# A change to a kernel

A Trainium2 kernel in raw Bass. Each change is traced through the code before it is run; then its result is given, and at the end why.

## The inputs

The reference program's inputs, by name, type and shape:

~~~text
x: float32 [3125, 64]
src: int32 [100000]
dst: int32 [100000]
edge_attr_64: float32 [100000, 64]
L0_gnn_Wq: float32 [64, 256]
L0_gnn_Wk: float32 [64, 256]
L0_gnn_Wv: float32 [64, 256]
L0_gnn_Wo: float32 [256, 64]
L0_gnn_gamma: float32 [64]
L0_gnn_beta: float32 [64]
L1_gnn_W0: float32 [3, 64, 64]
L1_gnn_b0: float32 [64]
L1_gnn_W1: float32 [3, 64, 64]
L1_gnn_b1: float32 [64]
L2_gnn_W1: float32 [64, 128]
L2_gnn_b1: float32 [128]
L2_gnn_ln_g: float32 [128]
L2_gnn_ln_b: float32 [128]
L2_gnn_W2: float32 [128, 64]
L2_gnn_b2: float32 [64]
L2_gnn_eps: float32 [1]
L3_gnn_fc_w: float32 [64, 64]
L3_gnn_attn_w: float32 [1, 128]
~~~

## The kernel

This version passes the check below. Parts that the changes do not touch are left out, as marked.

~~~python
from contextlib import ExitStack
import numpy as np
import concourse.bass as bass
import concourse.mybir as mybir
F32 = mybir.dt.float32
BF16 = mybir.dt.bfloat16
I32 = mybir.dt.int32
I16 = mybir.dt.int16
ALU = mybir.AluOpType
ACT = mybir.ActivationFunctionType
AX = mybir.AxisListType
P = 128
# ... lines 13 to 16 left out
NB = -(-N // P)
NP = NB * P
# ... lines 19 to 23 left out
W = 40
# ... lines 25 to 30 left out
Q = 4
# ... lines 32 to 41 left out
C2 = 40
CE = E // C2
TC = CE // TP
HALF = TC // 2
# ... lines 46 to 80 left out
class Own:
    def __init__(self, eng, sem, base=0):
        self.eng, self.sem, self.base, self.n = eng, sem, base, 0
    def did(self, ins):
        ins.then_inc(self.sem, 1)
        self.n += 1
        return self.n
    def settle(self, step=None):
        self.eng.wait_ge(self.sem, self.base + (step or self.n))
# ... lines 90 to 110 left out
def front(nc, I, S, sb, sem):
# ... lines 112 to 127 left out
    X, tmp = (take(NB * D).rearrange(blocks, b=NB) for _ in range(2))
# ... lines 129 to 131 left out
    srcT, dstT, cutT = (take(TB * TP, I32).rearrange(tilerows, c=TB) for _ in range(3))
    fields = [take(TB * TP).rearrange(tilerows, c=TB) for _ in range(4)]
    end_of_fields, at[0] = at[0], here
    rank, main, over_, xa, xb, t1 = (take(K)[0:TP, :] for _ in range(6))
# ... lines 136 to 144 left out
    src, dst, hiI, cbI = (take(K, I32)[0:TP, :] for _ in range(4))
# ... lines 146 to 179 left out
    q = {n: sem("f_" + n) for n in (
# ... lines 181 to 186 left out
    S.clears = 1 + NB
    upto = lambda b: LATE + b * (C2 - LATE) // NB
    with nc.Block() as block:
        @block.sync
        def _(sp):
            sp.dma_start(src.rearrange("p (c t) -> p c t", t=TC), I["src"].rearrange("(c p t) -> p c t", p=TP, t=TC)).then_inc(q["src"], 16)
            sp.wait_ge(q["pads"], 3)
            for raw, to, done in ((I["src"], srcT, q["srcT"]), (I["dst"], dstT, q["dstT"])):
                cut = (TB - 1) * P * TP
                sp.dma_start(to[:, 0:TB - 1, :], raw[0:cut].rearrange("(c r e) -> r c e", r=P, e=TP)).then_inc(done, 16)
                sp.dma_start(to[0:TL, TB - 1, :], raw[cut:E].rearrange("(r e) -> r e", e=TP)).then_inc(done, 16)
# ... lines 198 to 213 left out
        def _(g):
# ... lines 215 to 253 left out
        def _(v):
# ... lines 255 to 266 left out
            own.did(v.tensor_copy(S.identb[:, :], S.ident[:, :]))
# ... lines 268 to 424 left out
        def _(act):
            def clear(c0, c1):
                act.dma_start(S.sorted[c0 * SLOTS:c1 * SLOTS, :].rearrange("(c p r) w -> p c (r w)", p=P, r=SLOTS // P),
                              zrow.unsqueeze(1).to_broadcast([P, c1 - c0, ZL])).then_inc(S.cleared, 16)
            act.wait_ge(q["zero"], 1)
            for n, k in enumerate((2, 4, 3, 0)):
                act.wait_ge(q["turned"], n + 1)
                for c0, c1, bank in ((0, 4, 4), (4, TB, 5)):
                    g0, g1 = c0 * P // T, min(c1 * P // T, G)
                    to = edges[0:TP, g0:g1, k, :] if k != 4 else edges.bitcast(I32)[0:TP, g0:g1, k, :]
                    act.copy(to, S.bank[bank + 2 * (n % 2)][0:TP, 0:(g1 - g0) * T].rearrange("p (g t) -> p g t", t=T)).then_inc(q["brought"], 1)
# ... lines 436 to 449 left out
            def kept(b0, b1):
                act.wait_ge(q["rt"], b1)
                for half in range(2):
                    for k in range(2):
                        act.dma_start(S.rt[half * D:(half + 1) * D, k:H:2, PAD + b0 * P:PAD + b1 * P],
# ... lines 455 to 479 left out
        def _(pe):
# ... lines 481 to 562 left out
def bring_half(nc, I, S, sp, c, hf):
    part = slice(hf * HALF, (hf + 1) * HALF)
    by_edge = "(p t) f -> p t f"
    sp.dma_start(S.load[0:TP, hf, :, 0:D], I["edge_attr_64"][bass.ds(c * CE, CE), :].rearrange(by_edge, t=TC)[:, part, :]
                 ).then_inc(S.landed[hf], 16)
    with nc.allow_non_contiguous_dma(reason="two node numbers behind each row of features"):
        sp.dma_start(S.load[0:TP, hf, :, D:D + 2], S.pairs[bass.ds(c * CE, CE), :].rearrange(by_edge, t=TC)[:, part, :]
                     ).then_inc(S.landed[hf], 16)
    sp.dma_start(S.to[:, hf, :], S.pos[:, bass.ds(c * TC + hf * HALF, HALF)]).then_inc(S.landed[hf], 16)
def attend(nc, I, S, sb, sem):
# ... lines 573 to 591 left out
    q = {n: sem("a_" + n) for n in (
        "rwin0", "rwin1", "zero", "spot_free",
        "lo", "squares", "lo_free", "hot", "hot_free", "turned", "moved", "scores", "scores_free", "soft", "expo", "ao", "ao_free", "carrier",
        "edges_free", "counted", "count_free", "u", "u_free", "zeros", "proj", "proj_free", "own")}
    landed, got = ([sem(f"a_{n}{s}") for s in range(Q)] for n in ("edges", "got"))
    STEPS = 8
    half = NB * NP // 2
    third1, third2 = 32000, 64000
    SEEN = OFF[-1] + SUB
# ... lines 601 to 607 left out
    with nc.Block() as block:
        @block.sync
        def _(sp):
            n = quads_of(sp)
            def begin(i, s):
                g = sp.value_load(S.items[bass.ds(i, 1), 0:1], min_val=0, max_val=G - 1)
                sp.wait_ge(q["spot_free"], i + 1)
                sp.dma_start(spot[:, s, :], S.items[bass.ds(i, 1), :].to_broadcast([P, 2])).then_inc(landed[s], 16)
                sp.wait_ge(q["lo"], i + 1)
                sp.wait_ge(q["edges_free"], i + 1)
                sp.dma_start(edges[0:TP, s, :, :], S.edges[:, bass.ds(g, 1)].rearrange("p g k t -> p (g k) t")).then_inc(landed[s], 16)
            with sp.Fori(0, n) as j:
# ... lines 620 to 624 left out
            sp.dma_start(S.sorted[bass.ds(r + OVB, P), :], S.zrow[0:ROW].unsqueeze(0).to_broadcast([P, ROW])).then_inc(S.tail, 16)
            sp.wait_ge(S.padded, 1)
            for hf in range(2):
                bring_half(nc, I, S, sp, 0, hf)
        @block.gpsimd
        def _(g):
            g.memset(S.load[:, :, :, :], 0.0).then_inc(S.padded, 1)
# ... lines 632 to 636 left out
            g.memset(S.Apad[:, third2:2 * half].bitcast(F32), 0.0).then_inc(q["zero"], 1)
            with g.Fori(0, quads_of(g)) as j:
                for s in range(Q):
                    i = j * Q + s
                    g.wait_ge(landed[s], j * 32 + 32)
                    g.wait_ge(q["ao_free"], i + 1)
                    g.sem_inc(q["carrier"], 1)
                    for t in range(T):
                        g.indirect_dma_start(out=hsrc[:, s, t, :], out_offset=None, in_=S.h0[:, :],
                                             in_offset=bass.IndirectOffsetOnAxis(ap=edges.bitcast(I32)[:, s, 4, t:t + 1], axis=0)
                                             ).then_inc(got[s], 16)
        @block.vector
        def _(v):
# ... lines 650 to 659 left out
            v.memset(S.Apad[:, 2 * half:2 * half + PAD], 0.0).then_inc(q["zero"], 1)
            v.wait_ge(q["zero"], 5)
            def place(own, s, seen):
                v.wait_ge(landed[s], seen)
# ... lines 664 to 666 left out
            with v.Fori(0, quads_of(v)) as j:
                for s in range(Q):
# ... lines 669 to 674 left out
                    def add_counts(k):
                        w = W // 2 if k == 0 else SEEN - W // 2
                        part = S.Apad[:, 0:NB * NP].rearrange("p (b n) -> p b n", b=NB)[:, :, bass.ds(b + k * (W // 2), w)]
# ... lines 678 to 714 left out
                    if odd:
                        v.wait_ge(q["proj"], pair + 2)
                        own.step(v.tensor_tensor(S.hpw[:, bass.ds(before, SEEN)], S.hpw[:, bass.ds(before, SEEN)],
                                                 S.ps[0:D, 3584:3584 + SEEN], ALU.add))
                        v.tensor_tensor(S.hpw[:, bass.ds(b0, SEEN)], S.hpw[:, bass.ds(b0, SEEN)],
# ... lines 720 to 724 left out
            v.tensor_tensor(S.hpw[:, bass.ds(b, SEEN)], S.hpw[:, bass.ds(b, SEEN)], S.ps[0:D, 3584:3584 + SEEN], ALU.add)
        @block.scalar
        def _(act):
# ... lines 728 to 738 left out
            def window(s, seen):
                act.wait_ge(landed[s], seen)
                act.sem_inc(q["carrier"], 1)
                b = act.value_load(spot[0:1, s, 1:2], min_val=0, max_val=LASTB)
                act.dma_start(rwin[:, s % 2, :, :], S.rt[:, :, bass.ds(b, W)]).then_inc(q[f"rwin{s % 2}"], 16)
            def rows(n, s, seen):
                act.wait_ge(landed[s], seen)
# ... lines 746 to 753 left out
            with act.Fori(0, quads_of(act)) as j:
# ... lines 755 to 769 left out
        def _(pe):
# ... lines 771 to 787 left out
            def project(pair, c):
                pe.wait_ge(q["u_free"], pair * 2 + c + 1)
                pe.wait_ge(q["proj_free"], pair + 1)
                pe.sem_inc(q["carrier"], 1)
                to = S.ps[0:D, 3584:3584 + c * W].rearrange("d (s w) -> d s w", s=c)[:, :, 0:SEEN]
                for h in range(H):
                    mm = pe.matmul(to, S.Mo[:, h * D:(h + 1) * D], U[:, 0:c, h * W:h * W + SEEN],
# ... lines 795 to 804 left out
            with pe.Fori(0, n) as j:
# ... lines 806 to 834 left out
                    pe.sem_inc(q["lo_free"], 1)
                    pe.sem_inc(q["counted"], 1)
                    if odd:
                        project(pair, 2)
            weigh(n * Q, Q - 1)
            project(n * (Q // 2), 1)
def split3(nc, own, src, parts):
    v = nc.vector
    own.step(v.tensor_copy(parts[:, :, 0, :], src))
    own.step(v.tensor_tensor(src, src, parts[:, :, 0, :], ALU.subtract))
    own.step(v.tensor_copy(parts[:, :, 1, :], src))
    own.step(v.tensor_tensor(parts[:, :, 2, :], src, parts[:, :, 1, :], ALU.subtract))
TAKE = 2
AHEAD = 2
def take_back(S, sp, r, rows):
    counts = S.A.rearrange("p (b k n) -> p b k n", b=NB, k=2)
    sp.dma_start(counts[:, r:r + rows], S.counts[r:r + rows].rearrange("b k p n -> p b k n")).then_inc(S.back[r // TAKE], 16)
def spread(nc, I, S, sb, sem):
    f3 = [P, NB, D]
    flat = "p b f -> p (b f)"
    work = sb("w_work", [P, 6784], F32)
    view = lambda a, b: work[:, a:b]
    T0, T1, X = (view(k * NB * D, (k + 1) * NB * D).rearrange("p (b f) -> p b f", f=D) for k in range(3))
    T2 = X
    XT = view(5600, 5600 + 2 * P)[0:D, :].rearrange("p (s c) -> p s c", s=2)
    turnedY = view(5856, 5856 + 5 * D).rearrange("p (m f) -> p m f", m=5)
    fresh = view(6176, 6176 + 5 * D).rearrange("p (m f) -> p m f", m=5)
    offdiag = view(6176, 6176 + P // 2).bitcast(BF16)
    pieces = (S.R[:, 0:NB * SP3 * D // 2].bitcast(BF16), view(3200, 3200 + NB * SP3 * D // 2).bitcast(BF16))
    parts = S.R[:, 0:NB * SP3 * D // 2].bitcast(BF16).rearrange("p (b s f) -> p b s f", b=NB, s=SP3)
    dinv = sb("t_dinv", [P, 3, NB], F32)
    eps = sb("t_eps", [P, 1], F32)
    diag = view(5600, 5600 + P)
    L = S.L
    st = sb("t_st", [P, 4, NB], F32)[:, :, :]
    deg = sb("t_deg", [P, 4, NB], F32)
    gam = sb("t_gam", [P, 2, D], F32)
    ones = sb("t_ones", [P, 1], BF16)
    red = sb("c_red", [P, 2, D], F32)
    Wc = sb("c_w", [D, 2, 3, D], F32)
    bias = sb("c_b", [P, 2, D], F32)
    zeros = sb("c_zeros", [P, SP3 * D], BF16)
    UN = 5
    assert NB % UN == 0
    load, to = S.load, S.to
    GROUPS = ((0, 7), (7, 13), (13, 19), (19, NB))
    GN = len(GROUPS)
    GB = max(z - a for a, z in GROUPS)
    WIDE = GB * P
    size = lambda n: GROUPS[n % GN][1] - GROUPS[n % GN][0]
    cols_of = lambda n: slice(*GROUPS[n % GN])
    es = view(0, 2 * NB * ROW).rearrange("p (s b c) -> p s b c", s=2, b=NB)
    msg = view(4000, 4000 + 2 * GB * D).rearrange("p (s b f) -> p s b f", s=2, b=GB)
    lo = view(4896, 4896 + WIDE).bitcast(BF16).rearrange("p (s b w) -> p s b w", s=2, b=GB)
    ohg = view(5792, 5792 + SP3 * D // 2).bitcast(BF16)
    oslo = view(5888, 5888 + NB).bitcast(BF16)[:, 0:NB]
    ramp1 = view(5920, 5920 + P)
    ramp1b = view(6048, 6048 + P // 2).bitcast(BF16)
    hi128 = view(6112, 6112 + NB)
    ge0, ok = (view(6140 + 2 * NB * k, 6140 + 2 * NB * (k + 1)).rearrange("p (s b) -> p s b", s=2) for k in range(2))
    slo = view(6240, 6240 + NB).bitcast(BF16).rearrange("p (s b) -> p s b", s=2)
    oes = view(6700, 6700 + ROW)
    omsg = view(6444, 6444 + D)
    spot = view(6510, 6514).bitcast(I32).rearrange("p (s c) -> p s c", s=2)
    oidx = view(6514, 6518).bitcast(I32)
    ohT = S.R[:, 0:WIDE].bitcast(BF16).rearrange("p (s w) -> p s w", s=2)
    hw = S.R[:, 896:896 + SP3 * D].bitcast(BF16).rearrange("p (s k f) -> p s k f", s=2, k=SP3)
    dl = S.R[:, 1088:1088 + NB].bitcast(BF16).rearrange("p (s b) -> p s b", s=2)
    rampI = view(6522, 6522 + P).bitcast(I32)
    hiI = view(6650, 6650 + NB).bitcast(I32)
    left = S.R[:, 1116:1116 + 2 * GB * D].rearrange("p (s b f) -> p s b f", s=2, b=GB)
    low = S.R[:, 1116 + 2 * GB * D:1116 + 3 * GB * D].bitcast(BF16).rearrange("p (s b f) -> p s b f", s=2, b=GB)
    upper = lambda t: t.bitcast(BF16).rearrange("p s b (f u) -> p s b f u", u=2)[:, :, :, :, 1]
    mp = (upper(msg), upper(left), low)
    omp = view(6340, 6340 + SP3 * D // 2).bitcast(BF16).rearrange("p (d f) -> p d f", d=SP3)
    pidx = S.R[:, 1114:1116]
    pidxI = view(6675, 6676).bitcast(I32)
    q = {n: sem("t_" + n) for n in (
        "x", "h", "gam", "own", "pair", "back_v", "back_a", "hpt", "hpt_free", "one", "var", "root", "turned",
        "rdeg", "rootd", "store", "stored", "var2", "root2", "pads", "all", "row", "rowc")}
# ... lines 915 to 921 stand in the diff
    spans = [S.bank[k][:, 0:WIDE // 2].bitcast(BF16) for k in range(2)]
    assert 5 * 2 * NB + 25 <= 6444 and 1116 + GB * SP3 * D <= 2460 and 4896 + WIDE <= 5792
    groups = [(i, j, min(4, i - j)) for i in range(1, NB) for j in range(0, i, 4)]
    KEPT = (0, 2, 5, 10, 15, 20, NB)
    kept = [sem(f"t_kept{k}") for k in range(len(KEPT) - 1)]
# ... lines 927 to 933 stand in the diff
    ACC = 2048
    acc = S.ps[:, ACC:ACC + NB * D].rearrange("p (b f) -> p b f", f=D)
    def block_at(r, c):
        return S.A[:, r * NP + c * P:r * NP + (c + 1) * P]
    def pairs_of(eng):
        return eng.value_load(S.ovn[0:1, 6:7], min_val=1, max_val=-(-(C2 * MAXWIN2 + 1) // 2))
    def rest_of(eng):
        return eng.value_load(S.ovn[0:1, 1:2], min_val=1, max_val=-(-E // P))
    with nc.Block() as block:
# ... lines 943 to 958 stand in the diff
            for c in range(FEW):
                both(c)
            sp.wait_ge(q["pads"], 1)
            sp.dma_start(X[:, 0:NB - 1, :], I["x"][0:(NB - 1) * P, :].rearrange("(b p) f -> p b f", p=P)).then_inc(q["x"], 16)
            sp.dma_start(X[0:LAST, NB - 1, :], I["x"][(NB - 1) * P:N, :]).then_inc(q["x"], 16)
            sp.dma_start(gam[:, 0, :], I["L0_gnn_gamma"].unsqueeze(0).to_broadcast([P, D])).then_inc(q["gam"], 16)
            sp.dma_start(gam[:, 1, :], I["L0_gnn_beta"].unsqueeze(0).to_broadcast([P, D])).then_inc(q["gam"], 16)
            for k, (w, b) in enumerate(((I["L1_gnn_W0"], I["L1_gnn_b0"]), (I["L1_gnn_W1"], I["L1_gnn_b1"]))):
                sp.dma_start(Wc[:, k, :, :], w.rearrange("k i o -> i k o")).then_inc(qc["w"], 16)
                sp.dma_start(bias[:, k, :], b.unsqueeze(0).to_broadcast([P, D])).then_inc(qc["w"], 16)
            sp.dma_start(eps[:, :], I["L2_gnn_eps"].unsqueeze(0).to_broadcast([P, 1])).then_inc(q["gam"], 16)
            with sp.Fori(FEW, AFTER) as c:
                both(c)
            sp.wait_ge(q["turned"], 1)
            sp.dma_start(L.W1[0:D, :], I["L2_gnn_W1"]).then_inc(qc["tail"], 16)
            sp.dma_start(L.W1[D:D + 1, :], I["L2_gnn_b1"].unsqueeze(0)).then_inc(qc["tail"], 16)
            sp.dma_start(L.W2, I["L2_gnn_W2"]).then_inc(qc["tail"], 16)
            sp.dma_start(L.b2, I["L2_gnn_b2"].unsqueeze(0).to_broadcast([P, D])).then_inc(qc["tail"], 16)
            sp.dma_start(L.fc, I["L3_gnn_fc_w"]).then_inc(qc["tail"], 16)
            with nc.allow_non_contiguous_dma(reason="three columns of up to 128 values, once"):
                sp.dma_start(L.att, I["L3_gnn_attn_w"].rearrange("o (k c) -> c (o k)", k=2)).then_inc(qc["tail"], 16)
                sp.dma_start(L.g, I["L2_gnn_ln_g"].unsqueeze(1)).then_inc(qc["tail"], 16)
                sp.dma_start(L.b, I["L2_gnn_ln_b"].unsqueeze(1)).then_inc(qc["tail"], 16)
# ... lines 982 to 988 stand in the diff
            with sp.Fori(0, rest) as k:
                sp.wait_ge(qm["o_free"], k + 1)
                sp.dma_start(oes, S.sorted[bass.ds(k * P + OVB, P), :]).then_inc(qm["oes"], 16)
            sp.wait_ge(qm["ohg"], rest * 16)
            sp.wait_ge(props[3]["prod"], NB)
            for r in range(AHEAD):
                take_back(S, sp, r * TAKE, TAKE)
        @block.gpsimd
        def _(g):
            nc.clear_and_free_semaphores(S.done)
            g.iota(rampI, pattern=[[1, P]], base=1, channel_multiplier=0).then_inc(qm["consti"], 1)
            g.iota(hiI, pattern=[[P, NB]], base=0, channel_multiplier=0).then_inc(qm["consti"], 1)
            g.iota(pidxI, pattern=[[0, 1]], base=0, channel_multiplier=1).then_inc(qm["consti"], 1)
            g.wait_ge(S.tail, 16)
            with g.Fori(0, C2) as c:
                for hf in range(2):
                    g.wait_ge(S.landed[hf], c * 48 + 48)
                    g.sem_inc(qr["carrier"], 1)
                    for t in range(HALF):
# ... lines 1008 to 1015 stand in the diff
                g.wait_ge(qm["oes"], k * 16 + 16)
                g.sem_inc(qr["carrier"], 1)
                g.tensor_scalar(oidx[:, 0:1], oes[:, D + 1:D + 2], -1.0, 0.0, ALU.add, ALU.max).then_inc(qm["oidx"], 1)
                g.wait_ge(qm["oidx"], k + 1)
                g.sem_inc(qr["carrier"], 1)
                g.indirect_dma_start(out=ohg, out_offset=None, in_=S.h3.rearrange("n s f -> n (s f)"),
                                     in_offset=bass.IndirectOffsetOnAxis(ap=oidx[:, 0:1], axis=0)).then_inc(qm["ohg"], 16)
        @block.tensor
        def _(pe):
            def turn_sums(g):
                if g >= 2:
                    pe.wait_ge(q["hpt_free"], g - 1)
                for b in range(8 * g, min(8 * g + 8, NB)):
                    mm = pe.transpose(S.ps[:, 3072 + 512 * (g % 2) + D * (b % 8):3072 + 512 * (g % 2) + D * (b % 8) + D],
                                      S.hpT[:, b * P:(b + 1) * P], S.ident[0:D, 0:D])
                mm.then_inc(q["hpt"], 1)
            turn_sums(0)
            turn_sums(1)
            pe.wait_ge(kept[0], 16)
            for n, (i, j, c) in enumerate(groups):
                if n == 52:
                    turn_sums(2)
                    turn_sums(3)
                if j == 0 and i in KEPT:
                    pe.wait_ge(kept[KEPT.index(i)], 16)
                if n >= 3:
# ... lines 1042 to 1048 stand in the diff
            pe.wait_ge(q["back_v"], len(groups))
            pe.wait_ge(q["back_a"], len(groups))
            for n in range(7):
                for b in range(4 * n, min(4 * n + 4, NB)):
                    if b % 4 == 0 and n >= 6:
                        pe.wait_ge(q["one"], n - 5)
                    mm = pe.matmul(S.bank[n % 6][:, (b % 4) * P:(b % 4 + 1) * P], S.A[:, b * (NP + P):b * (NP + P) + P],
                                   S.identb[:, :], start=True, stop=True)
                mm.then_inc(q["all"], 1)
            pe.wait_ge(q["one"], 7)
            for n in range(7):
                w = min(512, NP - 512 * n)
                if n == 6:
                    pe.wait_ge(q["rowc"], 1)
# ... lines 1063 to 1068 stand in the diff
                mm = pe.transpose(S.bank[7][:, b:b + 1], S.hpT[0:1, b * P:(b + 1) * P], S.ident[0:1, 0:1])
            mm.then_inc(q["turned"], 1)
            pe.wait_ge(qc["ready"], 1)
            pe.wait_ge(cl["wd"], 1)
            for b in range(NB + 1):
                if b < NB:
                    if b >= 2:
                        pe.wait_ge(cl["xt"], b - 1)
                    pe.transpose(S.bank[4 + b % 2][0:D, 0:P], T0[:, b, :], S.ident[:, :]).then_inc(cl["tp"], 1)
                if b >= 1:
                    c = b - 1
                    pe.wait_ge(cl["xt"], c + 1)
                    if c >= 2:
# ... lines 1082 to 1087 stand in the diff
                pe.sem_inc(qr["carrier"], 1)
                pe.transpose(S.bank[5][0:D, 0:P], fresh[:, m, :], S.ident[:, :]).then_inc(cl["tp"], 1)
            def weigh_block(b, m):
                pe.wait_ge(cl["xt"], b + NB + 1)
                pe.wait_ge(cl["yfree"], b + NB)
                pe.matmul(S.bank[6 + m % 2][:, 0:3 * D], XT[:, m % 2, :], Wc[:, 1, :, :].rearrange("p k o -> p (k o)"),
                          start=True, stop=True).then_inc(cl["y"], 1)
            def block_of(k, i, m, linear):
                p = props[k]
                part = pieces[k % 2]
                pe.wait_ge(p["free"], i * UN + m + 1)
                for j in range(NB):
                    if m == 0 and (j == 0 or j > 20):
                        pe.wait_ge(cl["lo"], NB * k + (21 if j == 0 else j + 1))
                    if linear and j == 8:
                        turn_block(i * UN + (m - 1), (m - 1) % UN)
                    if linear and j == 17:
# ... lines 1105 to 1110 stand in the diff
                    for m in range(UN):
                        block_of(k, 0, m, m >= 1)
                    for i in range(1, NB // UN):
                        for m in range(UN):
                            block_of(k, i, m, True)
                    turn_block(NB - 1, UN - 1)
                    weigh_block(NB - 1, UN - 1)
                else:
                    for i in range(NB // UN):
# ... lines 1120 to 1125 stand in the diff
                mm = pe.matmul(S.bank[4 + n][:, 0:w], diag, T0.rearrange(flat)[:, 512 * n:512 * n + w], start=True, stop=False,
                               skip_group_check=True)
            mm.then_inc(qm["seeded"], 1)
            pe.wait_ge(qm["dl"], 1)
            for n in range(2):
                for b in range(size(n)):
                    c = GROUPS[n][0] + b
                    mm = pe.transpose(spans[n][:, b * P:(b + 1) * P], dl[:, 0, c:c + 1].to_broadcast([P, P]), S.identb[:, :])
                mm.then_inc(qm["bc"], 1)
            pe.wait_ge(qm["hw0"], 16)
            pe.wait_ge(qm["oht"], 1)
            for b in range(size(0)):
                for d in range(SP3):
                    mm = pe.matmul(S.bank[2][:, b * D:(b + 1) * D], ohT[:, 0, b * P:(b + 1) * P], hw[:, 0, d, :],
                                   start=(d == 0), stop=(d == SP3 - 1))
            mm.then_inc(qm["hg"], 1)
            with pe.Fori(0, pairs_of(pe)) as jj:
                for s in range(2):
                    i = jj * 2 + s
                    def broadcast(n):
                        k, s1 = n % 2, (s + n // GN) % 2
                        if n == GN:
                            pe.wait_ge(qm["dl"], i + 2)
                        for b in range(size(n)):
# ... lines 1150 to 1155 stand in the diff
                        if n == GN:
                            pe.wait_ge(qm[f"hw{s1}"], jj * 16 + 16 + 16 * s)
                        pe.wait_ge(qm["oht"], i * GN + n + 1)
                        for b in range(size(n)):
                            for d in range(SP3):
                                mm = pe.matmul(S.bank[2 + k][:, b * D:(b + 1) * D],
                                               ohT[:, k, b * P:(b + 1) * P], hw[:, s1, d, :], start=(d == 0), stop=(d == SP3 - 1))
                        mm.then_inc(qm["hg"], 1)
                    def scatter(n):
                        k = n % 2
                        pe.wait_ge(qm["lo"], i * GN + n + 1)
                        pe.wait_ge(qm["low"], i * GN + n + 1)
                        for b in range(size(n)):
                            for d in range(SP3):
                                mm = pe.matmul(acc[:, GROUPS[n][0] + b, :], lo[:, k, b, :], mp[d][:, k, b, :], start=False, stop=False,
                                               skip_group_check=True)
                        mm.then_inc(qm["sc"], 1)
                    for n in range(GN):
                        gather(n + 1)
                        broadcast(n + 2)
                        scatter(n)
            with pe.Fori(0, rest_of(pe)) as k:
                pe.wait_ge(qm["omsg"], k + 1)
                for n in range(GN):
                    pe.wait_ge(qm["ob"], k * GN + n + 1)
                    for b in range(size(n)):
                        for d in range(SP3):
                            mm = pe.matmul(acc[:, GROUPS[n][0] + b, :], lo[:, n % 2, b, :], omp[:, d, :], start=False, stop=False,
                                           skip_group_check=True)
                    mm.then_inc(qm["ob_free"], 1)
        @block.scalar
        def _(act):
            def keep(k):
                r0, r1 = KEPT[k], KEPT[k + 1]
                act.dma_start(S.counts[r0:r1].rearrange("b k p n -> p b k n"), counts[:, r0:r1]).then_inc(kept[k], 16)
            for k in range(3):
                keep(k)
            for n, (i, j, c) in enumerate(groups):
                if j == 0 and i in STAGE:
                    keep(STAGE.index(i) + 3)
                act.wait_ge(q["pair"], n + 1)
                act.copy(S.A[:, i * NP + j * P:i * NP + (j + c) * P], S.bank[n % 3 * 2 + 1][:, 0:c * P]).then_inc(q["back_a"], 1)
            act.wait_ge(q["var"], 1)
            root(nc, st, NB).then_inc(q["root"], 1)
            act.wait_ge(q["store"], 1)
            act.dma_start(S.xs.rearrange("(p b) f -> p b f", p=P), X).then_inc(q["stored"], 16)
            act.wait_ge(q["var2"], 1)
            root(nc, st, NB).then_inc(q["root2"], 1)
            for n in range(7):
                w = min(512, NP - 512 * n)
                act.wait_ge(q["row"], n + 1)
                act.copy(S.hpT[0:1, 512 * n:512 * n + w], S.bank[n % 6][0:1, 0:w]).then_inc(q["rowc"], 1)
            act.wait_ge(q["rdeg"], 1)
            nc.scalar.activation(deg[:, 2, :], deg[:, 1, :], ACT.Sqrt).then_inc(q["rootd"], 1)
            def piece(k, b, d):
                return pieces[k % 2][:, bass.ds(b * (SP3 * D) + d * D, D)]
            def turned_block(b, n, slot, bank):
                act.wait_ge(cl["tp"], n + 1)
                nc.scalar.activation(XT[:, slot, :], bank[0:D, 0:P], ACT.Relu).then_inc(cl["xt"], 1)
            def scaled(b, n, m, bank):
                act.wait_ge(cl["y"], n + 1)
                nc.scalar.activation(turnedY[:, m, :], bank[:, 2 * D:3 * D], ACT.Copy, scale=dinv[:, 0, bass.ds(b, 1)]).then_inc(cl["t"], 1)
                act.wait_ge(cl["t"], n + 1)
            def high(k, b, src):
                act.copy(piece(k, b, 0), src).then_inc(cl["hi"], 1)
            def middle(k, b, src):
                act.wait_ge(cl["r"], b + NB * k + 1)
                act.copy(piece(k, b, 1), src).then_inc(cl["mid"], 1)
            act.wait_ge(cl["wd"], 2)
            for b in range(NB):
                if b >= 2:
                    act.wait_ge(cl["y"], b - 1)
                turned_block(b, b, b % 2, S.bank[4 + b % 2])
                if b >= UN:
                    act.wait_ge(cl["lo"], b - UN + 1)
                scaled(b, b, b % UN, S.bank[6 + b % 2])
                high(0, b, turnedY[:, b % UN, :])
                if b >= 1:
                    middle(0, b - 1, turnedY[:, (b - 1) % UN, :])
            middle(0, NB - 1, turnedY[:, (NB - 1) % UN, :])
            act.wait_ge(q["stored"], 16)
            for k in range(1, 4):
                with act.Fori(0, NB // UN) as i:
                    for m in range(UN):
                        b = i * UN + m
                        if k == 2:
                            act.wait_ge(cl["y"], b + NB)
                            turned_block(b, b + NB, m % 2, S.bank[5])
                            act.wait_ge(cl["lo"], b + (2 * NB - UN + 1))
                            scaled(b, b + NB, m, S.bank[6 + m % 2])
                            src = turnedY[:, m, :]
                        else:
                            act.wait_ge(props[k - 1]["sum"], b + 1)
                            src = T1.rearrange(flat)[:, bass.ds(b * D, D)]
# ... lines 1250 to 1263 left out
            def chunk_of(i):
                return act.value_load(S.items2[bass.ds(i, 1), 0:1], min_val=0, max_val=C2 - 1)
            def base_of(i):
                return act.value_load(S.items2[bass.ds(i, 1), 1:2], min_val=0, max_val=NP3 - P)
            def bring(i, s, g, b):
                act.dma_start(spot[:, s, :], S.items2[bass.ds(i, 1), :].to_broadcast([P, 2])).then_inc(qm[f"spot{s}"], 16)
                act.dma_start(hw[:, s, :, :], S.h3[bass.ds(b, P)]).then_inc(qm[f"hw{s}"], 16)
                act.wait_ge(qr["ready"], g * 2 + 2)
                act.dma_start(es[:, s, :, :], S.sorted[bass.ds(g * SLOTS, SLOTS), :].rearrange("(p b) c -> p b c", p=P)).then_inc(qm[f"es{s}"], 16)
# ... lines 1273 to 1277 left out
            with act.Fori(0, n) as jj:
                for s in range(2):
                    i = jj * 2 + s
                    for g in range(GN):
                        k, m = g % 2, size(g)
                        act.wait_ge(qm["x"], i * GN + g + 1)
# ... lines 1284 to 1293 left out
            act.sem_inc(qr["carrier"], 1)
        @block.vector
        def _(v):
# ... lines 1297 to 1299 left out
            own.step(v.tensor_scalar(offdiag, S.identb[:, :], -1.0, 1.0, ALU.mult, ALU.add))
# ... lines 1301 to 1335 left out
            v.sem_inc(qc["ready"], 1)
# ... lines 1337 to 1351 left out
            def block(t, b):
                return t[:, bass.ds(b * D, D)]
            def weighed(c, b, n, bank):
                v.wait_ge(cl["t"], n + 1)
                v.tensor_scalar(block(f1, b), bank[:, D:2 * D], dinv[:, 0, bass.ds(b, 1)], None, ALU.mult).then_inc(cl["y1"], 1)
                v.tensor_tensor(block(f0, b), bank[:, 0:D], bias[:, c, :], ALU.add).then_inc(cl["yfree"], 1)
                v.wait_ge(cl["y1"], n + 1)
            def remainder(k, b, src):
                v.wait_ge(cl["hi"], b + NB * k + 1)
                v.tensor_tensor(src, src, pieces[k % 2][:, bass.ds(b * (SP3 * D), D)], ALU.subtract).then_inc(cl["r"], 1)
            def lowest(k, b, src):
                v.wait_ge(cl["mid"], b + NB * k + 1)
                v.tensor_tensor(pieces[k % 2][:, bass.ds(b * (SP3 * D) + 2 * D, D)], src,
                                pieces[k % 2][:, bass.ds(b * (SP3 * D) + D, D)], ALU.subtract).then_inc(cl["lo"], 1)
            def summed(k, i, m, factor, target):
                p = props[k]
                mine = Own(v, p["own"], i * (UN * 2) + m * 2)
                b = i * UN + m
# ... lines 1370 to 1372 left out
                mine.step(v.scalar_tensor_tensor(block(target, b) if k != 1 else fresh[:, m, :], red[:, m % 2, :], dinv[:, factor, bass.ds(b, 1)], block(target, b),
                                                 ALU.mult, ALU.add))
                v.sem_inc(p["sum"] if k != 1 else cl["out"], 1)
            for b in range(NB):
                weighed(0, b, b, S.bank[6 + b % 2])
                remainder(0, b, turnedY[:, b % UN, :])
                if b >= 1:
                    lowest(0, b - 1, turnedY[:, (b - 1) % UN, :])
                if b == NB // 2:
                    v.sem_inc(props[0]["free"], UN)
            lowest(0, NB - 1, turnedY[:, (NB - 1) % UN, :])
            v.wait_ge(q["stored"], 16)
            def linear(i, m):
                b, slot = i * UN + (m - 1), (m - 1) % UN
# ... lines 1387 to 1389 left out
            for k in range(4):
                if k == 1:
                    for m in range(UN):
# ... lines 1393 to 1395 left out
                    with v.Fori(1, NB // UN) as i:
                        for m in range(UN):
                            summed(1, i, m, 2, f0)
                            linear(i, m)
                    v.sem_inc(props[2]["free"], UN)
                    linear(NB // UN, 0)
                else:
                    with v.Fori(0, NB // UN) as i:
                        for m in range(UN):
                            summed(k, i, m, 1 if k != 3 else 2, f1 if k != 3 else f0)
                            if k != 3:
                                remainder(k + 1, i * UN + m, block(f1, i * UN + m))
                                lowest(k + 1, i * UN + m, block(f1, i * UN + m))
                    if k != 3:
                        v.sem_inc(props[k + 1]["free"], UN)
# ... lines 1411 to 1446 left out
            with v.Fori(0, pairs_of(v)) as jj:
                for s in range(2):
                    i = jj * 2 + s
                    for n in range(GN):
                        k, m, cols = n % 2, size(n), cols_of(n)
                        v.wait_ge(qm["hg"], i * GN + n + 1)
                        v.wait_ge(qm["sc"], i * GN + n + 1)
                        v.tensor_tensor(msg[:, k, 0:m, :], S.bank[2 + k][:, 0:m * D].rearrange("p (b f) -> p b f", f=D),
                                        es[:, s, cols, 0:D], ALU.add).then_inc(qm["x"], 1)
                        there(1 - k, n + 1, i * GN)
                        v.wait_ge(qm["hi"], i * GN + n + 1)
# ... lines 1458 to 1460 left out
                        v.wait_ge(qm["rem"], i * GN + n + 1)
# ... lines 1462 to 1469 left out
            v.wait_ge(qm["sc"], pairs_of(v) * (2 * GN) + 2)
            v.sem_inc(qm["ob_free"], 2)
            REST = 8
            with v.Fori(0, rest_of(v)) as k:
# ... lines 1474 to 1476 left out
                def rows(n):
                    v.wait_ge(qm["ob_free"], k * GN + n + 1)
# ... lines 1479 to 1492 left out
                for n in range(2, GN):
                    rows(n)
                v.wait_ge(qm["ob_free"], k * GN + GN + 2)
                v.sem_inc(qm["o_free"], 1)
                assert mine.n == REST
def mlp(nc, I, S, sem):
# ... lines 1499 to 1501 left out
    W = GB * P
# ... lines 1503 to 1511 left out
    run, seen = S.rows[:, 0, :], S.rows[:, 1, :].bitcast(BF16).rearrange("p (s n) -> p s n", s=2)
    turned, hidden, back, second, third, last = S.bank[0], (S.bank[1], S.bank[2]), S.bank[3], S.bank[4], S.bank[5], S.bank[6]
    q = {n: sem("l_" + n) for n in (
# ... lines 1515 to 1524 left out
    with nc.Block() as block:
        @block.sync
        def _(sp):
# ... lines 1528 to 1530 left out
        def _(g):
            nc.clear_and_free_semaphores(S.over)
        @block.tensor
        def _(pe):
# ... lines 1535 to 1598 left out
        def _(act):
# ... lines 1600 to 1662 left out
        def _(v):
# ... lines 1664 to 1689 left out
            def highest(b):
                v.wait_ge(q["seen"], b + 1)
                v.wait_ge(q["max"], b + 1)
                v.scalar_tensor_tensor(run, seen[:, b % 2, :], Z[:, b, D:D + 1], run, ALU.min, ALU.max).then_inc(q["max"], 1)
# ... lines 1694 to 1698 left out
            v.memset(run, -BIG / 2).then_inc(q["max"], 1)
# ... lines 1700 to 1708 left out
def gat(nc, I, S, sb, sem, out):
# ... lines 1710 to 1713 left out
    sc = sb("g_s", [P, 2, NB], F32)
    run = rows[:, 0, :]
# ... lines 1716 to 1720 left out
    q = {n: sem("g_" + n) for n in (
# ... lines 1722 to 1727 left out
    with nc.Block() as block:
        @block.scalar
        def _(act):
# ... lines 1731 to 1733 left out
            for b in range(NB):
                for k in range(NC):
                    act.wait_ge(q["y"], b * NC + k + 1)
                    part = wide[:, CUT[k]:CUT[k + 1]]
                    nc.scalar.activation(part, part, ACT.Exp, bias=sc[:, 1, b:b + 1]).then_inc(q["e"], 1)
# ... lines 1739 to 1742 left out
        def _(pe):
            for n in range(GR):
                for c in range(4 * n, min(4 * n + 4, NB)):
                    mm = pe.transpose(S.bank[n][:, (c % 4) * P:(c % 4 + 1) * P], run[:, c * P:(c + 1) * P], S.ident[:, :])
# ... lines 1747 to 1776 left out
        def _(v):
            own = Own(v, q["own"])
            own.did(v.tensor_scalar(sc[:, 0, :], Z[:, :, D], 0.99, None, ALU.mult))
            own.did(v.tensor_scalar(sc[:, 1, :], Z[:, :, D], 0.01, None, ALU.mult))
# ... lines 1781 to 1804 left out
            for n in range(NB * NC):
# ... lines 1806 to 1808 left out
                v.scalar_tensor_tensor(wide[:, CUT[k]:CUT[k + 1]], r1[:, CUT[k]:CUT[k + 1]], sc[:, 0, b:b + 1],
# ... lines 1810 to 1816 left out
            den = sc.rearrange("p k b -> p (k b)")
# ... lines 1818 to 1829 left out
        def _(sp):
# ... lines 1831 to 1838 left out
def build(nc, I, out):
    with ExitStack() as ctx:
# ... lines 1841 to 1843 left out
        def sem(name):
            taken.append(nc.alloc_semaphore(name))
            return taken[-1]
# ... lines 1847 to 1849 left out
        S = Shared()
        S.Apad = keep("A", [P, PAD + NB * NP], BF16)
        S.A = S.Apad[:, PAD:PAD + NB * NP]
        S.ident = keep("ident", [P, P], F32)
        S.identb = keep("identb", [P, P], BF16)
        S.count = keep("count", [1, 3], I32)
        S.ovn = keep("ovn", [1, 8], I32)
        S.cleared, S.tail, S.padded = (nc.alloc_semaphore(n) for n in ("cleared", "tail", "padded"))
        S.back = [nc.alloc_semaphore(f"back{k}") for k in range(-(-NB // TAKE))]
        S.landed = [nc.alloc_semaphore(f"landed{hf}") for hf in range(2)]
        S.ps = ctx.enter_context(nc.psum_tensor("ps", [P, 4096], F32))
        S.bank = [S.ps[:, 512 * k:512 * (k + 1)] for k in range(8)]
        S.items = dram("items", [P * IC, 2], I32)
        S.h0, S.xs, S.hs, S.x2 = (dram(n, [NP, D]) for n in ("h0", "x1", "h1", "x2"))
        S.edges = dram("edge_table", [TP, G, 5, T])
        S.rt = dram("rt", [2 * D, H, NPW])
        S.h3 = dram("h3", [NP3, SP3, D], BF16)
        S.items2 = dram("items2", [P * IC2, 2], I32)
        S.pairs = dram("edge_pairs", [E, 2])
        S.pos = dram("places", [P, C2 * TC], I32)
        S.sorted = dram("sorted_edges", [SORTED + SPARE, ROW])
        S.zrow = dram("zero_row", [ROW])
        S.counts = dram("counts", [NB, 2, P, NP // 2], BF16)
        with ExitStack() as graph:
            S.R = sb_in(graph)("R", [P, NPW], F32)
            loads = ctx.enter_context(ExitStack())
            S.load = sb_in(loads)("r_load", [P, 2, HALF, ROW], F32)
            S.to = sb_in(loads)("r_to", [P, 2, HALF], I32)
# ... lines 1878 to 1880 left out
            with ExitStack() as layer0:
# ... lines 1882 to 1884 left out
                with ExitStack() as scratch:
                    front(nc, I, S, sb_in(scratch), sem)
                S.before = list(taken)
                taken.clear()
                with ExitStack() as scratch:
                    attend(nc, I, S, sb_in(scratch), sem)
                S.done = list(taken)
                taken.clear()
            with ExitStack() as scratch:
                spread(nc, I, S, sb_in(scratch), sem)
            S.over = list(taken)
            loads.close()
            with ExitStack() as tail:
# ... lines 1898 to 1900 left out
                mlp(nc, I, S, sem)
                with ExitStack() as scratch:
                    gat(nc, I, S, sb_in(scratch), sem, out)
# ... lines 1904 to 1921 left out
~~~

## The check

Each version is built for the chip and then run in the instruction-level simulator with its race detector on. The run must end, and the outputs must be finite and agree with the reference within bounds. A version can fail by a data race, a semaphore race, a deadlock, NaN or inf, wrong values, a read of memory that it has not written, or a refusal by the build. The simulator fills memory that was never written with NaN and refuses most reads of bytes that still belong to an earlier tile.

## Change 1, to the kernel above

~~~diff
--- before.py
+++ after.py
@@ -915,7 +915,7 @@
     qc = {n: sem("c_" + n) for n in ("w", "ready", "var", "root", "x", "xdone", "hdone", "h", "tail", "stored", "zeros")}
     props = [{n: sem(f"c_{n}{k}") for n in ("prod", "free", "own", "sum") if (n, k) != ("sum", 1)} for k in range(4)]
     cl = {n: sem("k_" + n) for n in ("tp", "xt", "y", "t", "y1", "yfree", "hi", "r", "mid", "lo", "out", "wd")}
-    qr = {n: sem("r_" + n) for n in ("sc0", "sc1", "ready", "carrier", "run", "step", "go")}
+    qr = {n: sem("r_" + n) for n in ("sc0", "sc1", "ready", "carrier", "pace")}
     qm = {n: sem("m_" + n) for n in (
         "es0", "es1", "hw0", "hw1", "spot0", "spot1", "const", "consti", "own", "own2", "dl", "bc", "oht", "hg", "x", "hi", "rem", "low", "lo",
         "sc", "seeded", "oes", "oidx", "ohg", "ob", "ob_free", "omsg", "o_free")}
@@ -927,7 +927,8 @@
     STAGE = (1, 4, 7)
     counts = S.A.rearrange("p (b k n) -> p b k n", b=NB, k=2)
     AFTER = 16
-    STRIDE = 3
+    LEAD = 8
+    PACED = (0, 1, 3, 4, 6)
     FEW = 2
     RUN = HALF // 2
     RUNS = HALF // RUN
@@ -943,16 +944,9 @@
         @block.sync
         def _(sp):
             sp.dma_start(T0, S.h0.rearrange("(b p) f -> p b f", p=P)).then_inc(q["h"], 16)
-            sp.sem_inc(qr["go"], 1)
-            def answer(c, hf):
-                for r in range(RUNS):
-                    sp.wait_ge(qr["run"], c * 2 * RUNS + hf * RUNS + r + 1)
-                    for _ in range(STRIDE):
-                        sp.sem_inc(qr["step"], 1)
-                    sp.sem_inc(qr["go"], 1)
+            sp.sem_inc(qr["pace"], LEAD)
             def both(c):
                 for hf in range(2):
-                    answer(c, hf)
                     sp.wait_ge(qr[f"sc{hf}"], c * (16 * HALF) + 16 * HALF)
                     sp.sem_inc(qr["ready"], 1)
                     bring_half(nc, I, S, sp, c + 1, hf)
@@ -982,7 +976,6 @@
             with sp.Fori(AFTER, C2 - 1) as c:
                 both(c)
             for hf in range(2):
-                answer(C2 - 1, hf)
                 sp.wait_ge(qr[f"sc{hf}"], C2 * 16 * HALF)
                 sp.sem_inc(qr["ready"], 1)
             rest = rest_of(sp)
@@ -1008,8 +1001,7 @@
                         g.indirect_dma_start(out=S.sorted, out_offset=bass.IndirectOffsetOnAxis(ap=to[:, hf, t:t + 1], axis=0),
                                              in_=load[:, hf, t, :], in_offset=None).then_inc(qr[f"sc{hf}"], 16)
                         if t % RUN == RUN - 1:
-                            g.sem_inc(qr["run"], 1)
-                            g.wait_ge(qr["go"], c * 2 * RUNS + hf * RUNS + t // RUN + 1)
+                            g.wait_ge(qr["pace"], c * 2 * RUNS + hf * RUNS + t // RUN + 1)
                             g.sem_inc(qr["carrier"], 1)
             g.wait_ge(qc["stored"], 48)
             with g.Fori(0, rest_of(g)) as k:
@@ -1042,7 +1034,9 @@
                     pe.wait_ge(q["back_v"], n - 2)
                     pe.wait_ge(q["back_a"], n - 2)
                 for m in range(c):
-                    pe.matmul(S.bank[n % 3 * 2][:, m * P:(m + 1) * P], block_at(i, j + m), S.identb[:, :], start=True, stop=True)
+                    mm = pe.matmul(S.bank[n % 3 * 2][:, m * P:(m + 1) * P], block_at(i, j + m), S.identb[:, :], start=True, stop=True)
+                if n % 7 == 6:
+                    mm.then_inc(qr["pace"], 1)
                 for m in range(c):
                     mm = pe.matmul(S.bank[n % 3 * 2 + 1][:, m * P:(m + 1) * P], block_at(j + m, i), S.identb[:, :], start=True, stop=True)
                 mm.then_inc(q["pair"], 1)
@@ -1063,6 +1057,8 @@
                 for j in range(NB):
                     mm = pe.matmul(S.bank[n % 6][0:1, 0:w], ones[:, :], S.A[:, j * NP + 512 * n:j * NP + 512 * n + w],
                                    start=(j == 0), stop=(j == NB - 1))
+                    if j == NB // 2:
+                        mm.then_inc(qr["pace"], 1)
                 mm.then_inc(q["row"], 1)
             pe.wait_ge(q["rowc"], 7)
             for b in range(NB):
@@ -1082,6 +1078,8 @@
                         pe.wait_ge(cl["yfree"], c - 1)
                     pe.matmul(S.bank[6 + c % 2][:, 0:3 * D], XT[:, c % 2, :], Wc[:, 0, :, :].rearrange("p k o -> p (k o)"),
                               start=True, stop=True).then_inc(cl["y"], 1)
+                    if c % 3 == 2:
+                        pe.sem_inc(qr["pace"], 1)
             def turn_block(b, m):
                 pe.wait_ge(cl["out"], b + 1)
                 pe.wait_ge(cl["xt"], b + NB)
@@ -1105,6 +1103,8 @@
                         weigh_block(i * UN + (m - 1), (m - 1) % UN)
                     mm = pe.matmul(S.bank[m][:, 0:SP3 * D], block_at(j, i * UN + m),
                                    part[:, j * SP3 * D:(j + 1) * SP3 * D], start=(j == 0), stop=(j == NB - 1))
+                    if j == NB // 2 and (i * UN + m) % 2 == 1:
+                        mm.then_inc(qr["pace"], 1)
                 mm.then_inc(p["prod"], 1)
             for k in range(4):
                 if k == 1:
@@ -1120,6 +1120,7 @@
                         for m in range(UN):
                             block_of(k, i, m, False)
             pe.sem_inc(qm["sc"], 2)
+            pe.sem_inc(qr["pace"], 4)
             pe.wait_ge(qc["h"], 2)
             for n in range(4):
                 w = min(512, NB * D - 512 * n)
@@ -1150,6 +1151,8 @@
                             c = GROUPS[n % GN][0] + b
                             mm = pe.transpose(spans[k][:, b * P:(b + 1) * P], dl[:, s1, c:c + 1].to_broadcast([P, P]),
                                               S.identb[:, :])
+                            if b == 0 and s * GN + n - 2 in PACED:
+                                mm.then_inc(qr["pace"], 1)
                         mm.then_inc(qm["bc"], 1)
                     def gather(n):
                         k, s1 = n % 2, (s + n // GN) % 2
~~~

### Trace

**Step 1, the hunks in order.**
- `qr`: semaphores `run`, `step` and `go` go, `pace` comes.
- Constants: `STRIDE` goes; `LEAD = 8` and `PACED = (0, 1, 3, 4, 6)` come.
- SP start: `sp.sem_inc(qr["pace"], LEAD)` replaces the first `go`; `answer` and its call in `both` go.
- SP end: the last `answer(C2 - 1, hf)` goes.
- GpSimd: after each run of scatters it waits on `pace` instead of `go`, with the same count; the `run` increment goes.
- PE pair loop: the last matmul of the first half increments `pace` when `n % 7 == 6`.
- PE row sums: the matmul with `j == NB // 2` increments it.
- PE first linear: `pe.sem_inc` when `c % 3 == 2`.
- `block_of`: a matmul increment for odd blocks.
- After the propagations: `pe.sem_inc(qr["pace"], 4)`.
- `broadcast`: an increment on the transpose with `b == 0` in listed positions.

No buffer, bank or shape changes.

**Step 2, sizes.** `turnedY` spans `5856` to `5856 + 5 * D` and `fresh` starts at 6176, which fits D = 64. `range(7)` over blocks of four with `NB % UN == 0` and `KEPT` ending above 20 give NB = 25. `GN` is 4 and `UN` is 5. `RUN = HALF // 2` gives two runs per half for HALF of 4 or more, hence four waits per chunk and 160 in all, the last at `39 * 4 + 2 + 1 + 1 = 160`.

**Step 3, does PE supply enough?** `groups` holds, for i from 1 to 24, ceil(i/4) entries: 4 + 8 + 12 + 16 + 20 + 24 = 84. `n % 7 == 6` hits at 6, 13, ..., 83, which is 12. Row sums add 7. `c % 3 == 2` hits 2, 5, ..., 23, which is 8. `block_of` adds 12 odd blocks for each of four k, which is 48; `i`, `m` and `j` are Python integers in every caller. The closing increment adds 4. With `LEAD` the sum is 8 + 12 + 7 + 8 + 48 + 4 = 87 before the item loop.

In the item loop `broadcast(n + 2)` is called with 2 to 5, so `s * GN + n - 2` runs 0 to 7 and five positions are listed: 5 per pair.

**Step 4, can the item loop starve?** Act waits `qr["ready"]` at `g * 2 + 2` before it loads chunk g. All scatters of chunk g are issued once `pace` reaches 4g + 3. With the sparsest supply of one item per chunk, pair jj needs chunk 2jj + 1, thus 8jj + 7. At the start of pair jj there are 87 + 5jj. First pair: 7 against 87. Pair 10: 87 against 137. Pair 19: 159 against 182. After 20 pairs the total is 187, above 160. More items per chunk only add supply. How `ovn` counts items is left out, so fewer than one item per chunk cannot be excluded, but nothing printed suggests it.

**Step 5, can the early phases starve?** SP runs `both(0)` and `both(1)` before it loads `X`, `gam` and `Wc`. Chunk 1 needs 4 + 3 = 7, and `LEAD` gives 8 without PE, so those loads cannot wait on PE. `Fori(FEW, AFTER)` ends with chunk 15, which needs 63; PE passes 59 after k = 1 and 71 after k = 2. `q["turned"]` itself does not depend on SP reaching it. The `L` loads come after; who waits `qc["tail"]` is left out.

**Step 6, one instruction with two increments?** In the pair loop the first half's `mm` is replaced by the second half's before `q["pair"]`. In the row sums and in `block_of` the increment sits on j = 12, and `row` or `prod` on j = 24. In `broadcast` it sits on b = 0, while `bc` sits on b = 5 or 6, since sizes are 7 or 6. All are distinct.

**Step 7, do removed semaphores leave a waiter?** The printed lines show `go` waited only in the replaced GpSimd line and `run` only in `answer`; `step` was never waited. Scatter completion is still waited by SP at `qr[f"sc{hf}"]` before `bring_half` reuses `load`, so the data order does not rest on `pace`.

**Step 8, who can meet a wait on `pace`?** GpSimd's first wait is `pace >= 1`. Two engines increment: SP with `sp.sem_inc(qr["pace"], LEAD)` and PE with `mm.then_inc(qr["pace"], 1)` at n = 6. Is PE's first increment ordered after SP's? The Trainium skill's architecture overview says each engine has its own instruction stream and that they synchronize only through semaphores.

Before n = 6 PE waits `kept[...]` (increments of Act's DMAs), and `back_v` and `back_a` at 4. Act's printed path to there waits `q["pair"]`, which is PE's own. The Vector lines behind `back_v` are left out. A wait there on `q["h"]` would not help: that DMA is issued before `sem_inc`, and its completion says nothing of the later instruction on SP. An SP event after `sem_inc` would, such as `q["x"]`, which stands behind two full chunks of scatters and so would be a costly wait before the fourth pair. No printed line orders the two.

So `pace >= 1` can be met by SP's 8 or by PE's first increment.

**Step 9, how do other shared semaphores compare?** `qm["ob_free"]` also takes increments from Vector and PE, but Vector adds its 2 after waiting `qm["sc"]`, and PE's wait for `qm["ob"]` comes after that. `q["zero"]` in `attend` is waited only at its full sum of 5. `qr["carrier"]` has many writers, and no printed line waits on it. The old `go` had SP as its only writer. `pace` has two writers and intermediate waits, with neither kind of closing line.

**Step 10, PE against itself.** `pe.sem_inc(qr["pace"], 4)` follows matmuls whose increments may be in flight. The PSUM page states that a sequencer increment waits only for dispatch of prior instructions, not their completion. Block 23's increment in k = 3 may therefore land after the 4. A wait such as `pace >= 83` can be met by either; this is the same kind of ambiguity, smaller. The first-linear `sem_inc` is safer, since the `rowc` wait at 7 forces the row matmuls to have finished.

**Step 11, weighing.** Values and buffers should stay right, because `pace` carries no data, and the counts suffice for liveness at one item per chunk. The fault met first is expected at the earliest `pace` waits: unordered increments from SP and PE on one semaphore with intermediate thresholds. It fails if the detector judges by ordering, and passes if it accepts pacing counts or if an unseen Vector wait orders the two. Deadlock from few items ranks well below. The forecast is a semaphore race.

Verdict before the run: it fails with a semaphore race (chance of passing: 40 in 100).

### Result

The version failed with a semaphore race.

~~~text
SemaphoreRace: PE (I-3926) increments semaphore 218:r_pace from 8 to 9 and is not ordered after Pool (I-3771)'s wait for it >= 1, which can be met by SP (I-3554) (incremented it to 8) and also by this update: on hardware the wait may pass after either.
~~~

## Trying a fix

Step 8 found it: I-3554 is SP's `sem_inc` of `LEAD` to 8, I-3926 PE's first matmul increment to 9, I-3771 Pool's wait for 1. PE must supply the lead itself, in order. Step 10's closing 4 needs PE's wait for `props[3]["prod"]` in front.

~~~diff
--- before.py
+++ after.py
@@ -945,5 +945,4 @@
         def _(sp):
             sp.dma_start(T0, S.h0.rearrange("(b p) f -> p b f", p=P)).then_inc(q["h"], 16)
-            sp.sem_inc(qr["pace"], LEAD)
             def both(c):
                 for hf in range(2):
@@ -1022,4 +1021,5 @@
                                       S.hpT[:, b * P:(b + 1) * P], S.ident[0:D, 0:D])
                 mm.then_inc(q["hpt"], 1)
+            pe.sem_inc(qr["pace"], LEAD)
             turn_sums(0)
             turn_sums(1)
@@ -1121,4 +1121,5 @@
                             block_of(k, i, m, False)
             pe.sem_inc(qm["sc"], 2)
+            pe.wait_ge(props[3]["prod"], NB)
             pe.sem_inc(qr["pace"], 4)
             pe.wait_ge(qc["h"], 2)
~~~

`pace` now has one writer. The lead of 8 precedes every matmul, as `sem_inc(qm["sc"], 2)` already does; `rowc` at 7 covers the linear increments, and `prod` at 25 the last 4. Totals stay 87 and 5 per pair, and the new wait needs only matmuls already issued. What remains is a second fault hidden by the first, likely in an ordering that `run` and `go` used to give left-out lines. Passing is the likelier outcome. Chance of passing: 82 in 100.

The patched version passed the check.

The run confirms that the detector accepts PE as the only writer of `pace`; it was not run on a chip. The patch removes the two-writer ambiguity that the message names and keeps every increment of the change. Since `pace` carries no data, it quiets the check rather than mends a fault that a chip would meet. The lead now comes from PE's stream, where no wait of that block precedes it. That PE "must" supply it is too strict: a wait in PE ordered behind SP's increment would also order the two. The comparison with `sem_inc(qm["sc"], 2)` holds only for the matmuls that increment `sc`; the propagation matmuls come before it. The wait for `props[3]["prod"]` holds PE's sequencer until its propagation matmuls have finished. No run tested that hunk alone, so its need is not proven.

## Why change 1 failed

For a wait for at least a count, an increment that the wait did not count is safe when it is ordered after the wait, or after the increments that the wait counted. It races only when it is ordered after neither. The rule is how the detector judges such waits, and step 8 had the facts for it. Before the change these lines were safe because `go` had SP as its only writer, always with `sem_inc`, so its increments came in one order.

By the code a chip would lose nothing: `pace` only throttles, and SP still waits for `qr[f"sc{hf}"]` before `bring_half` reuses the load buffer. A wait passed early changes timing only.

The trace in hindsight. The forecast was right. Step 8 decided it, and its `pace >= 1` case holds. The counts of steps 3 and 4 hold when recounted: 84 groups, 12 + 7 + 8 + 48 + 4 + 8 = 87, threshold 160, and 187 after 20 pairs. The patched version keeps them.

Step 5's "cannot wait on PE" and step 9's "full sum of 5" rest on left-out writers of `pads` and `zero`; step 4 rests on an unseen item count. The results leave these open.

Step 10's suspected second ambiguity, `pe.sem_inc(qr["pace"], 4)` after unfinished matmuls, was not reported. The patched version guards it with `pe.wait_ge(props[3]["prod"], NB)`, so the runs do not tell whether the detector would have objected.

To carry over. When a pacing semaphore gets a starting credit from one engine and increments from another, check whether any wait lies at a count that either could meet, and whether the increment that the wait did not count is ordered after that wait or after the increments that it counted. The credit can instead be given by the engine that makes the later increments, ahead of them in its own stream.
